# A change to a kernel

A Trainium2 kernel in raw Bass. Each change is traced through the code before it is run; then its result is given, and at the end why.

## The inputs

From the reference program:

~~~python
kernel_name = 'mk_audio_tower_d1_tok_audfeat2048_r4_5bfe39'
~~~

The reference program's inputs, by name, type and shape:

~~~text
x: float32 [64, 750, 1]
L0_tok_W: float32 [512, 128]
L0_tok_b: float32 [512]
L0_attn_Wq: float32 [512, 512]
L0_attn_Wk: float32 [512, 128]
L0_attn_Wv: float32 [512, 128]
L0_attn_Wo: float32 [512, 512]
L0_ffn_gate_w: float32 [8, 512]
L0_ffn_gate_bias: float32 [8]
L0_ffn_shared_gw: float32 [1408, 512]
L0_ffn_shared_dw: float32 [512, 704]
L0_ffn_up_w: float32 [8, 704, 512]
L0_ffn_down_w: float32 [8, 512, 352]
~~~

## The kernel

This version passes the check below. Parts that the changes do not touch are left out, as marked.

~~~python
from contextlib import ExitStack
import numpy as np
import concourse.bass as bass
from concourse import mybir
from concourse.alu_op_type import AluOpType as ALU
F32 = mybir.dt.float32
F32R = mybir.dt.float32r
BF16 = mybir.dt.bfloat16
I32 = mybir.dt.int32
U32 = mybir.dt.uint32
ACT = mybir.ActivationFunctionType
AX = mybir.AxisListType
P = 128
BATCH, SEQ = 64, 750
PATCH, STRIDE = 128, 64
NPOS = (SEQ - PATCH) // STRIDE + 1
TOK = BATCH * NPOS
D = 512
KC = D // P
TT = TOK // P
NKV, NGRP, HD = 4, 4, 32
THETA = 10000.0
QK = (NKV * NGRP + NKV) * HD
QKV = QK + NKV * HD
EPS = 1e-5
GB = 3
GQ = GB * NPOS
GK = 32
NG = -(-BATCH // GB)
TG = 4
AT = -(-NG // TG)
AG = [min(TG, NG - TG * a) for a in range(AT)]
TOKP = NG * GQ + GK
QROWS = NGRP * GQ
NEG = -1e30
E = 8
H = 352
SH = 2
HC = [P, P, H - 2 * P]
UPW = KC * 2 * H
WA = UPW + 2 * D
SLOT = UPW + 3 * D
NSLOT = SH + E
NB = (2 * TOK + E * (P - 1)) // P
EARLY = 3
J0 = SH * EARLY
LATE = SH * (TT - EARLY)
TMIN = 2 * TOK // P
PROJ_SLOT, SCORE_SLOT = 4, 5
EARLY_SLOT = 8
PLACES = [4, 5, 6, 7, 8, 9, 2, 3]
WRAP = 6
HI_BITS = -4096
WCH = [2 * H] * KC + [D] * 3
W_SPLITS = [0, 2, 3, 2] + [0, 0, 1, 1, 2, 1] + [2]
assert sum(W_SPLITS) == SH * len(WCH)
C_ID, C_TRI, C_ONE, C_MASK = 0, P, 2 * P, 3 * P
C_REV = C_MASK + GK
C_THR = C_REV + E
C_BLK = C_THR + TT
C_HEAD = C_BLK + NB + 1
C_ROPE = C_HEAD + NKV
C_END = C_ROPE + TT * 2 * HD
def build(nc, xT, tok_w, tok_b, consts, wqkv, wo, gate_w, gate_b, wa, wb, out):
    x_disp = nc.dram_tensor("x_disp", [(NB + 1) * P, D], F32, kind="Internal").ap()
    y_disp = nc.dram_tensor("y_disp", [NB * P, D], F32, kind="Internal").ap()
    out_rows = out.rearrange("b n d -> (b n) d")
    ctx = ExitStack()
    with ctx:
        def sb(name, shape, dt=F32):
            return ctx.enter_context(nc.sbuf_tensor(name, shape, dt))
        def sem(name):
            return ctx.enter_context(nc.semaphore(name))
        AUX = 2 * WCH[0] + 3 * P
        with ExitStack() as first:
            split = [first.enter_context(nc.sbuf_tensor(f"split{s}", [P, SLOT], F32R)) for s in range(NSLOT)]
            split.append(first.enter_context(nc.sbuf_tensor("split_aux", [P, AUX], F32R)))
        shared_w = sb("shared_w", [P, SH * SLOT])
        expert_w = sb("expert_w", [P, E * SLOT])
        aux = sb("aux", [P, AUX])
        def f32(o, n, rows=P):
            for t, start in ((aux, NSLOT * SLOT), (expert_w, SH * SLOT), (shared_w, 0)):
                if o >= start:
                    return t[0:rows, o - start:o - start + n]
        def parts(o, n, rows=P):
            s = min(o // SLOT, NSLOT)
            return split[s][0:rows, o - s * SLOT:o - s * SLOT + n]
# ... lines 88 to 109 left out
        slot_i = sb("slot_i", [P, 2, TT], I32)
        wtop = sb("wtop", [P, 2, TT])
        blk = sb("blk", [1, NB + 1], I32)
        place = sb("place", [1, NB + 1], I32)
        trip = sb("trip", [1, 2], I32)
        ps = ctx.enter_context(nc.psum_tensor("ps", [P, 8, 512], F32))
# ... lines 116 to 123 left out
        def front(n):
            at[0] += n
            return f32(at[0] - n, n)
        def start(s):
            assert at[0] <= s * SLOT
            at[0] = s * SLOT
        start(PROJ_SLOT)
        wqkv_sb = front(KC * QKV).rearrange("p (k n) -> p k n", k=KC)
        praw = front(NPOS * BATCH)
        pT = front(TOK)
        ropeA, ropeB = praw, pT
        start(SCORE_SLOT)
        QT = front(NGRP * TOKP)
        KD = [front(TG * P) for _ in range(2)]
        start(SCORE_SLOT + 1)
        VD, VB = ([front(TG * P) for _ in range(2)] for _ in range(2))
        wo_sb = front(NGRP * D).rearrange("p (g n) -> p g n", g=NGRP)
        start(SCORE_SLOT + 2)
        xnT = front(KC * TOKP).rearrange("p (k t) -> p k t", k=KC)
        yT = xnT
        PT = [front(TG * QROWS) for _ in range(2)]
        start(EARLY_SLOT)
        tokw = front(D)
        tokb = front(D)
        rope = front(TT * 2 * HD).rearrange("p (i c d) -> p i c d", i=TT, c=2)
        qkv = [front(QKV) for _ in range(2)]
        at[0] = EARLY_SLOT * SLOT + EARLY * 2 * D
        KT = front(TOKP)
        start(NSLOT - 1)
        VT = front(TOKP)
        xn = front(TT * D).rearrange("p (i d) -> p i d", i=TT)
        prob_at = at[0]
        prob = [front(TG * P) for _ in range(2)]
        assert at[0] <= NSLOT * SLOT
        at[0] = prob_at
        def routing(n):
            return front(n)
        sc, sbias, t0, t1, sel1, sel2, msel, pos = (routing(TT * E) for _ in range(8))
        m1, m2, r1, r2, wsum = (routing(TT) for _ in range(5))
        cnt, nblk, incl, base0 = (routing(E) for _ in range(4))
        over = routing(E * TT)
        baseT = routing(TT * E)
        blkc = routing((NB + 1) * E)
        blkf = routing(NB + 1)
        slotf = routing(2 * TT)
        assert at[0] <= NSLOT * SLOT
        yg = f32(6 * SLOT, 2 * TT * D).rearrange("p (c i d) -> p c i d", c=2, i=TT)
        def x_at(i):
            if i < EARLY:
                return EARLY_SLOT * SLOT + i * 2 * D
            return wtmp_at if i == EARLY else EARLY_SLOT * SLOT
        def xh(i):
            return parts(x_at(i), D).rearrange("p (k t) -> p k t", k=KC)
        def xl(i):
            return parts(x_at(i) + D, D).rearrange("p (k t) -> p k t", k=KC)
        hh = parts(hT_at, 3 * P)
        hl_at = wtmp_at + 2 * D
        hl = parts(hl_at, 3 * P)
        assert hl_at + 3 * P <= hT_at
        def tmp(late, n):
            return (xb if late else yb)[:, 0:n]
        lo_early, lo_late = (2, 3), (4, 5)
        def wchunk(s, n, view):
            return view(s * SLOT + sum(WCH[:n]), WCH[n], HC[2] if n == len(WCH) - 1 else P)
        l_x, l_tokw, l_tokb, l_cst, l_rope = (sem(n) for n in ("l_x", "l_tokw", "l_tokb", "l_cst", "l_rope"))
        l_qkv, l_wo, l_gate = sem("l_qkv"), sem("l_wo"), sem("l_gate")
        l_slot = [sem(f"l_slot{s}") for s in range(NSLOT)]
        l_again = sem("l_again0"), sem("l_again1")
        zeroed, scattered, xb_loaded = sem("zeroed"), sem("scattered"), sem("xb_loaded")
        experts_loaded = sem("experts_loaded")
        all_stored = sem("all_stored")
        y_stored, out_stored = sem("y_stored"), sem("out_stored")
        gathered = [sem(f"gathered{i}") for i in range(TT)]
        (tok_done, xnT_ps, qk_done, ropeT_ps, s_done, vB_ps, pT_ps, pv_done, wo_done, x2T_ps,
         logit_done, rank_done, xbT_ps) = (sem(n) for n in (
             "tok_done", "xnT_ps", "qk_done", "ropeT_ps", "s_done", "vB_ps", "pT_ps", "pv_done", "wo_done",
             "x2T_ps", "logit_done", "rank_done", "xbT_ps"))
        (bf_ready, xnT_ready, qkT_ready, v_ready, exp_done, yT_ready, x2T_ready, sig_done, xbT_ready) = (
            sem(n) for n in ("bf_ready", "xnT_ready", "qkT_ready", "v_ready", "exp_done", "yT_ready", "x2T_ready",
                             "sig_done", "xbT_ready"))
        (patch_ready, tok_used, stats_ready, xn_ready, rope_ready, kd_ready, vb_ready, sub_done, rden_ready, pT_ready,
         resid_done, xn2_ready, sel_ready, slot_ready, blk_ready, out_ready, dve_step) = (sem(n) for n in (
             "patch_ready", "tok_used", "stats_ready", "xn_ready", "rope_ready", "kd_ready", "vb_ready", "sub_done",
             "rden_ready", "pT_ready", "resid_done", "xn2_ready", "sel_ready", "slot_ready", "blk_ready", "out_ready", "dve_step"))
        const_ready, zero_ready, pad_ready, rstd_ready, qkr_ready, vd_ready, prob_ready, pool_step = (sem(n) for n in (
            "const_ready", "zero_ready", "pad_ready", "rstd_ready", "qkr_ready", "vd_ready", "prob_ready", "pool_step"))
        def pair(name):
            return [sem(name), sem("late_" + name)]
        g_done, u_done, hT_ps, y_done = pair("g_done"), pair("u_done"), pair("hT_ps"), pair("y_done")
        silu_done, hT_ready = pair("silu_done"), pair("hT_ready")
        h_done, y_used = pair("h_done"), pair("y_used")
        htmp_ready, hl_ready = pair("htmp_ready"), pair("hl_ready")
        wtmp_ready, xtmp_ready, xl_ready = (sem(n) for n in ("wtmp_ready", "xtmp_ready", "xl_ready"))
        wl_ready = [sem(f"wl_ready{s}") for s in range(SH)]
        wh_ready, xh_ready = sem("wh_ready"), sem("xh_ready")
        two_through = sem("two_through")
        late_wl_ready = sem("late_wl_ready")
        def proj_bank(i):
            return (4, 6, 0)[i % 3]
        def tiles_of(a):
            return min(TT, -(-(TG * (a + 1) * GQ + GK) // P))
        def up(s, k, half):
            return parts(s * SLOT + (2 * k + half) * H, H)
        def down(s, c):
            return parts(s * SLOT + UPW + c * D, D, HC[c])
        block = ctx.enter_context(nc.Block())
        @block.sync
        def _(sp):
            sp.dma_start(praw.rearrange("p (n b) -> p n b", n=NPOS),
                         bass.AP(xT.tensor, 0, [[BATCH, P], [STRIDE * BATCH, NPOS], [1, BATCH]])).then_inc(l_x, 16)
            sp.dma_start(tokb, bass.AP(tok_b.tensor, 0, [[0, P], [1, D]])).then_inc(l_tokb, 16)
            sp.dma_start(wqkv_sb, wqkv).then_inc(l_qkv, 16)
            sp.dma_start(gw[:], gate_w).then_inc(l_gate, 16)
            sp.dma_start(gb[:], bass.AP(gate_b.tensor, 0, [[0, P], [1, E]])).then_inc(l_gate, 16)
            def load_slot(s, w):
                sp.dma_start(f32(s * SLOT, WA), wa[w]).then_inc(l_slot[s], 16)
                sp.dma_start(f32(s * SLOT + WA, D, HC[2]), wb[w]).then_inc(l_slot[s], 16)
            def load_experts(first, last):
                for e in range(first, last):
                    load_slot(PLACES[e], SH + e)
            load_slot(0, 0)
            sp.dma_start(wo_sb, wo).then_inc(l_wo, 16)
            load_slot(1, 1)
            sp.wait_ge(zero_ready, 1)
            sp.dma_start(x_disp.rearrange("(b p) d -> p b d", p=P),
                         bass.AP(xb, 0, [[D, P], [0, NB + 1], [1, D]])).then_inc(zeroed, 16)
            sp.dma_start(y_disp[TMIN * P:, :].rearrange("(b p) d -> p b d", p=P),
                         bass.AP(xb, 0, [[D, P], [0, NB - TMIN], [1, D]])).then_inc(zeroed, 16)
            sp.wait_ge(ropeT_ps, TT)
            load_experts(0, 1)
            sp.wait_ge(s_done, AT)
            load_experts(1, 2)
            sp.wait_ge(wo_done, TT)
            load_experts(2, PLACES.index(EARLY_SLOT))
            sp.wait_ge(scattered, 2 * TT * 16)
            sp.wait_ge(blk_ready, 1)
            sp.dma_start(xb[:], x_disp[0:P, :]).then_inc(xb_loaded, 16)
            sp.wait_ge(u_done[0], J0)
            load_experts(PLACES.index(EARLY_SLOT), WRAP)
            last_b = sp.value_load(trip[0:1, 0:1], min_val=TMIN - 1, max_val=NB - 1)
            def load_x(b):
                sp.wait_ge(xbT_ps, b)
                sp.dma_start(xb[:], x_disp[bass.ds(b * P, P), :]).then_inc(xb_loaded, 16)
            def store_y(b):
                sp.wait_ge(y_used[0], b + (EARLY + 1))
                sp.dma_start(y_disp[bass.ds(b * P, P), :], yb[:]).then_inc(y_stored, 16)
            load_x(1)
            sp.wait_ge(y_done[0], EARLY)
            load_experts(WRAP, E)
            load_x(2)
            with sp.Fori(3, last_b + 2) as b:
                load_x(b)
                store_y(b - 3)
            store_y(last_b - 1)
            store_y(last_b)
            sp.wait_ge(y_stored, last_b * 16 + 16)
            sp.sem_inc(all_stored, 1)
            for i in range(TT):
                sp.wait_ge(out_ready, i + 1)
                sp.dma_start(out_rows[i * P:(i + 1) * P, :], hres[:, i, :]).then_inc(out_stored, 16)
            sp.wait_ge(out_stored, TT * 16)
        @block.tensor
        def _(pe):
            mm = nc.tensor.matmul
            def transposes(dst, srcs, ident_ap):
                for o, src in zip(dst, srcs):
                    last = nc.tensor.transpose(o, src, ident_ap)
                return last
            pe.wait_ge(patch_ready, 1)
            pe.wait_ge(l_tokw, 16)
            for i in range(TT):
                if i >= 2:
                    pe.wait_ge(tok_used, i - 1)
                mm(ps[:, i % 2, :], pT[:, i * P:(i + 1) * P], tokw, start=True, stop=True).then_inc(tok_done, 1)
            def norm_T(i):
                pe.wait_ge(xn_ready, i + 1)
                pe.wait_ge(l_cst, 16)
                if i >= 2:
                    pe.wait_ge(xnT_ready, i - 1)
                b = 2 + i % 2
                transposes([ps[:, b, k * P:(k + 1) * P] for k in range(KC)],
                           [xn[:, i, k * P:(k + 1) * P] for k in range(KC)], ident).then_inc(xnT_ps, 1)
            def project(i):
                pe.wait_ge(xnT_ready, i + 1)
                pe.wait_ge(l_qkv, 16)
                if i == 2:
                    pe.wait_ge(tok_used, TT)
                if i >= 3:
                    pe.wait_ge(qkT_ready, i - 2)
                b = proj_bank(i)
                for c in range(2):
                    for k in range(KC):
                        last = mm(ps[:, b + c, 0:QKV // 2], xnT[:, k, i * P:(i + 1) * P],
                                  wqkv_sb[:, k, c * (QKV // 2):(c + 1) * (QKV // 2)], start=(k == 0), stop=(k == KC - 1))
                last.then_inc(qk_done, 1)
            def rope_T(i):
                pe.wait_ge(qkr_ready, i + 1)
                pe.wait_ge(v_ready, i + 1)
                b = proj_bank(i)
                r = qkv[i % 2]
                transposes([ps[:, b + c // 4, (c % 4) * P:(c % 4 + 1) * P] for c in range(6)],
                           [r[:, c * P:(c + 1) * P] for c in range(6)], ident).then_inc(ropeT_ps, 1)
            def scores(a):
                n = AG[a] * P
                if a >= 2:
                    pe.wait_ge(sub_done, a - 1)
                mm(ps[0:QROWS, a % 2, 0:n], identb[0:QROWS, 0:QROWS],
                   maskb[0:QROWS, :].unsqueeze(1).to_broadcast([QROWS, AG[a] * NKV, GK]), start=True, stop=False)
                pe.wait_ge(kd_ready, a + 1)
                for j in range(AG[a]):
                    t = (TG * a + j) * GQ
                    last = mm(ps[0:QROWS, a % 2, j * P:(j + 1) * P], QT[:, t * NGRP:(t + GQ) * NGRP], KD[a % 2][:, j * P:(j + 1) * P],
                              start=False, stop=(j == AG[a] - 1))
                last.then_inc(s_done, 1)
            def value_blocks(a):
                pe.wait_ge(vd_ready, a + 1)
                if a >= 1:
                    pe.wait_ge(vb_ready, a)
                transposes([ps[:, 2, j * P:(j + 1) * P] for j in range(AG[a])],
                           [VD[a % 2][:, j * P:(j + 1) * P] for j in range(AG[a])], ident).then_inc(vB_ps, 1)
            def prob_T(a):
                pe.wait_ge(prob_ready, a + 1)
                if a >= 2:
                    pe.wait_ge(pT_ready, a - 1)
                transposes([ps[:, 4 + a % 2, j * QROWS:(j + 1) * QROWS] for j in range(AG[a])],
                           [prob[a % 2][0:QROWS, j * P:(j + 1) * P] for j in range(AG[a])],
                           ident[0:QROWS, 0:QROWS]).then_inc(pT_ps, 1)
            def prob_v(a):
                pe.wait_ge(pT_ready, a + 1)
                pe.wait_ge(vb_ready, a + 1)
                if a >= 1:
                    pe.wait_ge(yT_ready, a)
                for j in range(AG[a]):
                    c = slice(j * QROWS, (j + 1) * QROWS)
                    last = mm(ps[:, 6, c], VB[a % 2][:, j * P:(j + 1) * P], PT[a % 2][:, c], start=True, stop=True)
                last.then_inc(pv_done, 1)
            def out_proj(i):
                pe.wait_ge(yT_ready, min(i + 2, AT))
                pe.wait_ge(l_wo, 16)
                pe.wait_ge(resid_done, i) if i >= 1 else pe.wait_ge(xnT_ready, TT)
                for g in range(NGRP):
                    last = mm(ps[:, 3, :], yT[:, g, i * P:(i + 1) * P], wo_sb[:, g, :],
                              start=(g == 0), stop=(g == NGRP - 1))
                last.then_inc(wo_done, 1)
            def norm2_T(i):
                pe.wait_ge(xn2_ready, i + 1)
                if i >= 1:
                    pe.wait_ge(x2T_ready, i)
                transposes([ps[:, 7, k * P:(k + 1) * P] for k in range(KC)],
                           [xn[:, i, k * P:(k + 1) * P] for k in range(KC)], ident).then_inc(x2T_ps, 1)
            norm_T(0)
            for i in range(TT + 1):
                if i + 1 < TT:
                    norm_T(i + 1)
                if i >= 2:
                    rope_T(i - 2)
                if i < TT:
                    project(i)
            pe.wait_ge(bf_ready, 1)
            pe.wait_ge(xnT_ready, TT)
            pe.wait_ge(qkT_ready, tiles_of(1))
            scores(0)
            value_blocks(0)
            scores(1)
            value_blocks(1)
            rope_T(TT - 1)
            pe.wait_ge(qkT_ready, TT)
            for a in range(AT):
                if a + 2 < AT:
                    scores(a + 2)
                prob_T(a)
                if a >= 2:
                    out_proj(a - 2)
                prob_v(a)
                if a + 2 < AT:
                    value_blocks(a + 2)
                if a >= 3:
                    norm2_T(a - 3)
            out_proj(TT - 1)
            norm2_T(TT - 2)
            def logits(i):
                if i == 0:
                    pe.wait_ge(l_gate, 32)
                    pe.wait_ge(yT_ready, AT)
                pe.wait_ge(x2T_ready, i + 1)
                for k in range(KC):
                    last = mm(ps[:, 6, i * E:(i + 1) * E], xn2T[:, k, i * P:(i + 1) * P], gw[:, k, :],
                              start=(k == 0), stop=(k == KC - 1))
                last.then_inc(logit_done, 1)
            def ranks():
                pe.wait_ge(sel_ready, 1)
                mm(ps[:, 7, 0:TT * E], tri, msel, start=True, stop=True)
                mm(ps[:, 7, TT * E:2 * TT * E], ones, msel, start=True, stop=True).then_inc(rank_done, 1)
            def gate_up(ph, half, xk, w):
                for k in range(KC):
                    last = mm(ps[:, half, 0:H], xk(k), w(k, half), start=(k == 0), stop=(k == KC - 1))
                last.then_inc((u_done if half else g_done)[ph], 1)
            def hidden_T(ph, j):
                for c in range(3):
                    last = nc.tensor.transpose(ps[:, 4, c * P:(c + 1) * P], hg[:, c * P:(c + 1) * P], ident)
                last.then_inc(hT_ps[ph], 1)
            def down_proj(ph, j, w):
                pe.wait_ge(hT_ready[ph], j + 1)
                for c in range(3):
                    last = mm(ps[:, 5, :], hT[0:HC[c], c, :], w(c), start=(c == 0), stop=(c == 2))
                last.then_inc(y_done[ph], 1)
            def block_T(b):
                pe.wait_ge(xb_loaded, (b + 1) * 16)
                transposes([ps[:, 7, k * P:(k + 1) * P] for k in range(KC)],
                           [xb[:, k * P:(k + 1) * P] for k in range(KC)], ident).then_inc(xbT_ps, 1)
            def split_product(o, x_hi, x_lo, w_hi, w_lo, first, final):
                mm(o, x_hi, w_hi, start=first, stop=False)
                mm(o, x_hi, w_lo, start=False, stop=False)
                return mm(o, x_lo, w_hi, start=False, stop=final)
            def shared_gate_up(ph, j, half):
                i, s = j // SH + EARLY * ph, j % SH
                lo = (lo_early, lo_late)[ph][s]
                if half == 0 and s == 0:
                    pe.wait_ge(xh_ready, i + 1)
                    pe.wait_ge(xl_ready, i + 1)
                for k in range(KC):
                    last = split_product(ps[:, half, 0:H], xh(i)[:, k, :], xl(i)[:, k, :], up(s, k, half),
                                         up(lo, k, half), k == 0, k == KC - 1)
                last.then_inc((u_done if half else g_done)[ph], 1)
            def shared_down(ph, j):
                s = j % SH
# ... lines 450 to 460 left out
            pe.wait_ge(sub_done, AT)
            for j in range(J0):
                if j < SH:
                    pe.wait_ge(wh_ready, (j + 1) * len(WCH))
# ... lines 465 to 483 left out
            def entry(table, b, n):
                return pe.value_load(table[0:1, b:b + 1] if isinstance(b, int) else table[0:1, bass.ds(b, 1)],
                                     min_val=0, max_val=n)
            def expert_up(s):
                return lambda k, half: expert_w[:, bass.ds(s * SLOT + (k * 2 * H + half * H), H)]
            def expert_down(s):
                return lambda c: expert_w[0:HC[c], bass.ds(s * SLOT + (UPW + c * D), D)]
            def expert_step(b, tail):
                e, w = entry(blk, b, E - 1), expert_up(entry(place, b, E - 1))
                pe.wait_ge(experts_loaded, e + 1)
                pe.wait_ge(xbT_ready, b + 1)
                pe.wait_ge(h_done[0], b + J0)
                gate_up(0, 0, lambda k: xbT[:, k, :], w)
                hidden_T(0, b + (J0 - 1))
                gate_up(0, 1, lambda k: xbT[:, k, :], w)
                block_T(b + 1)
                tail()
            def expert_tail(b):
                w = expert_down(entry(place, b, E - 1))
                pe.wait_ge(y_used[0], b + EARLY)
                down_proj(0, b + J0, w)
            pe.wait_ge(slot_ready, 1)
            block_T(0)
            pe.wait_ge(blk_ready, 1)
            expert_step(0, lambda: shared_down(0, J0 - 1))
            last_b = pe.value_load(trip[0:1, 0:1], min_val=TMIN - 1, max_val=NB - 1)
            with pe.Fori(1, last_b + 1) as b:
                expert_step(b, lambda: expert_tail(b - 1))
            pe.wait_ge(late_wl_ready, SH * len(WCH))
            for j in range(LATE):
                pe.wait_ge(h_done[0], last_b + (J0 + 1)) if j == 0 else pe.wait_ge(h_done[1], j)
                shared_gate_up(1, j, 0)
                hidden_T(0, last_b + J0) if j == 0 else hidden_T(1, j - 1)
                shared_gate_up(1, j, 1)
                if j == 0:
                    expert_tail(last_b)
                    pe.wait_ge(y_used[0], last_b + (EARLY + 1))
                else:
                    shared_down(1, j - 1)
# ... lines 523 to 526 left out
        def _(act):
# ... lines 528 to 534 left out
            def norm_T(i):
                act.wait_ge(xnT_ps, i + 1)
                copy(xnT[:, :, i * P:(i + 1) * P], ps[:, 2 + i % 2, :].rearrange("p (k t) -> p k t", k=KC))\
                    .then_inc(xnT_ready, 1)
            def rope_T(i):
                act.wait_ge(ropeT_ps, i + 1)
                b = proj_bank(i)
                copy(QT[:, i * P * NGRP:(i + 1) * P * NGRP].rearrange("p (t g) -> p g t", g=NGRP),
                     ps[:, b, :].rearrange("p (g t) -> p g t", g=NGRP))
                copy(KT[:, i * P:(i + 1) * P], ps[:, b + 1, 0:P])
                copy(VT[:, i * P:(i + 1) * P], ps[:, b + 1, P:2 * P]).then_inc(qkT_ready, 1)
            def values(i):
                act.wait_ge(rope_ready, i + 1)
                if i >= 2:
                    act.wait_ge(ropeT_ps, i - 1)
                copy(qkv[i % 2][:, QK:], ps[:, proj_bank(i) + 1, QK - QKV // 2:QKV // 2]).then_inc(v_ready, 1)
            def weights_hi(n):
                act.wait_ge(wl_ready[n // len(WCH)], n % len(WCH) + 1)
                o, t = wchunk(n // len(WCH), n % len(WCH), parts), wtmp[n % 2]
                copy(o, t[0:o.shape[0], 0:o.shape[1]]).then_inc(wh_ready, 1)
# ... lines 555 to 568 left out
            def exps(a):
                n = AG[a] * P
                act.wait_ge(sub_done, a + 1)
                p = prob[a % 2][0:QROWS, 0:n]
                nc.scalar.activation(p, p, ACT.Exp).then_inc(exp_done, 1)
            def values_out(a):
                act.wait_ge(pv_done, a + 1)
                t = TG * a * GQ
                o = yT[:, :, t:t + AG[a] * GQ]
                copy(o, ps[:, 6, 0:AG[a] * QROWS].rearrange("p (t g) -> p g t", g=NGRP)).then_inc(yT_ready, 1)
            def norm2_T(i):
                act.wait_ge(x2T_ps, i + 1)
                copy(xn2T[:, :, i * P:(i + 1) * P], ps[:, 7, :].rearrange("p (k t) -> p k t", k=KC))\
                    .then_inc(x2T_ready, 1)
            def value_blocks(a):
                act.wait_ge(vB_ps, a + 1)
                if a >= 2:
                    act.wait_ge(pv_done, a - 1)
                copy(VB[a % 2][:, 0:AG[a] * P], ps[:, 2, 0:AG[a] * P]).then_inc(vb_ready, 1)
            def rows_hi(i):
                act.wait_ge(xtmp_ready, i + 1)
                copy(xh(i).rearrange("p k t -> p (k t)"), tmp(i == TT - 1, D)).then_inc(xh_ready, 1)
# ... lines 591 to 612 left out
            def silu(ph, j):
                act.wait_ge(g_done[ph], j + 1)
                nc.scalar.activation(hg[:, 0:H], ps[:, 0, 0:H], ACT.Silu).then_inc(silu_done[ph], 1)
            def hidden_T(j):
                act.wait_ge(hT_ps[0], j + 1)
                copy(hT.rearrange("p c t -> p (c t)"), ps[:, 4, 0:3 * P]).then_inc(hT_ready[0], 1)
            def hidden_hi(ph, j):
                act.wait_ge(htmp_ready[ph], j + 1)
                copy(hh, tmp(ph, 3 * P)).then_inc(hT_ready[ph], 1)
            def shared_silu(ph, j):
                if j > 0:
                    act.wait_ge(hT_ps[ph], j)
                silu(ph, j)
                if j > 0:
                    hidden_hi(ph, j - 1)
            def block_T(b):
                act.wait_ge(xbT_ps, b + 1)
                copy(xbT[:], ps[:, 7, :].rearrange("p (k t) -> p k t", k=KC)).then_inc(xbT_ready, 1)
# ... lines 631 to 634 left out
            act.wait_ge(logit_done, TT)
            nc.scalar.activation(sc, ps[:, 6, 0:TT * E], ACT.Sigmoid).then_inc(sig_done, 1)
            for j in range(2, J0):
                shared_silu(0, j)
            block_T(0)
            shared_silu(0, J0)
            block_T(1)
            last_b = act.value_load(trip[0:1, 0:1], min_val=TMIN - 1, max_val=NB - 1)
            with act.Fori(1, last_b + 1) as b:
                hidden_T(b + (J0 - 1))
                silu(0, b + J0)
                block_T(b + 1)
            hidden_T(last_b + J0)
            shared_silu(1, 0)
            rows_hi(TT - 1)
# ... lines 650 to 654 left out
        def _(dve):
            v = nc.vector
            steps = [0]
            def link(ins):
                steps[0] += 1
                ins.then_inc(dve_step, 1)
                dve.wait_ge(dve_step, steps[0])
# ... lines 662 to 664 left out
            def mean_var(i):
                link(v.bn_stats(stats[:, i % 2, :], hres[:, i, :]))
                v.bn_aggr(mv[:, i, :], stats[:, i % 2, :]).then_inc(stats_ready, 1)
            def embed(i):
                dve.wait_ge(tok_done, i + 1)
                if i == 0:
                    dve.wait_ge(l_tokb, 16)
                v.tensor_tensor(hres[:, i, :], ps[:, i % 2, :], tokb, ALU.add).then_inc(tok_used, 1)
                dve.wait_ge(tok_used, i + 1)
                mean_var(i)
            def normed(i, nth, done):
                dve.wait_ge(rstd_ready, nth + 1)
                v.tensor_scalar(xn[:, i, :], hres[:, i, :], mv[:, i, 0:1], rstd[:, i:i + 1],
                                ALU.subtract, ALU.mult).then_inc(done, 1)
            def rotate(i):
                dve.wait_ge(qk_done, i + 1)
# ... lines 681 to 686 left out
                def table(c, d0, d1, h):
                    return rope[:, i, c, d0:d1].unsqueeze(1).to_broadcast([P, h, d1 - d0])
                for c, h0, h1 in ((0, 0, n), (1, n, QK // HD)):
                    h = h1 - h0
                    src = ps[:, b + c, 0:h * HD].rearrange("p (h d) -> p h d", d=HD)
                    A, B = (x[:, h0 * HD:h1 * HD].rearrange("p (h d) -> p h d", d=HD) for x in (ropeA, ropeB))
                    v.tensor_tensor(A, src, table(0, 0, HD, h), ALU.mult)
                    v.tensor_tensor(B[:, :, 0:half], src[:, :, half:HD], table(1, 0, half, h), ALU.mult)
                    last = v.tensor_tensor(B[:, :, half:HD], src[:, :, 0:half], table(1, half, HD, h), ALU.mult)
                last.then_inc(rope_ready, 1)
            embed(0)
# ... lines 698 to 721 left out
            def split_rows(i):
                dve.wait_ge(x2T_ready, i + 1)
                if i >= 1:
                    dve.wait_ge(xh_ready, i)
                    dve.wait_ge(xl_ready, i)
                x, t = xn2T[:, :, i * P:(i + 1) * P], tmp(i == TT - 1, D).rearrange("p (k t) -> p k t", k=KC)
                v.tensor_scalar(t.bitcast(I32), x.bitcast(I32), HI_BITS, None, ALU.bitwise_and).then_inc(xtmp_ready, 1)
                dve.wait_ge(xtmp_ready, i + 1)
                v.tensor_tensor(xl(i), x, t, ALU.subtract).then_inc(xl_ready, 1)
# ... lines 731 to 734 left out
            def spread_k(a):
                n, t = AG[a], TG * a * GQ
                dve.wait_ge(qkT_ready, tiles_of(a))
                if a >= 2:
                    dve.wait_ge(s_done, a - 1)
                src = bass.AP(KT.tensor, KT.offset + t, [list(KT.ap[0]), [GQ, n], [0, NKV], [1, GK]])
                v.tensor_tensor(KD[a % 2][:, 0:n * P].rearrange("p (j n k) -> p j n k", j=n, k=GK), src, head_mask(n),
                                ALU.mult).then_inc(kd_ready, 1)
            def head_mask(n):
                return bass.AP(headm.tensor, headm.offset, [list(headm.ap[0]), [0, n], [1, NKV], [0, GK]])
            def cols(x):
                return x.rearrange("p (c k) -> p c k", k=GK)
            def soft_a(a):
                n = AG[a] * NKV
                dve.wait_ge(s_done, a + 1)
                s = cols(ps[0:QROWS, a % 2, 0:n * GK])
                link(v.tensor_reduce(nmax[0:QROWS, a % 2, 0:n], s, AX.X, ALU.max))
                if a >= 2:
                    dve.wait_ge(pT_ps, a - 1)
                v.tensor_tensor(cols(prob[a % 2][0:QROWS, 0:n * GK]), s,
                                nmax[0:QROWS, a % 2, 0:n].unsqueeze(2).to_broadcast([QROWS, n, GK]),
                                ALU.subtract).then_inc(sub_done, 1)
            def soft_b(a):
                n = AG[a] * NKV
                dve.wait_ge(exp_done, a + 1)
                p = cols(prob[a % 2][0:QROWS, 0:n * GK])
                link(v.tensor_reduce(esum[0:QROWS, a % 2, 0:n], p, AX.X, ALU.add))
                v.reciprocal(rden[0:QROWS, a % 2, 0:n], esum[0:QROWS, a % 2, 0:n]).then_inc(rden_ready, 1)
            def prob_T(a):
                dve.wait_ge(pT_ps, a + 1)
                if a >= 2:
                    dve.wait_ge(pv_done, a - 1)
                v.tensor_copy(PT[a % 2][:, 0:AG[a] * QROWS], ps[:, 4 + a % 2, 0:AG[a] * QROWS]).then_inc(pT_ready, 1)
            def residual(i):
                dve.wait_ge(wo_done, i + 1)
                v.tensor_tensor(hres[:, i, :], ps[:, 3, :], hres[:, i, :], ALU.add).then_inc(resid_done, 1)
                dve.wait_ge(resid_done, i + 1)
                mean_var(i)
            dve.wait_ge(pad_ready, 1)
            spread_k(0)
            spread_k(1)
            rotate(TT - 1)
            soft_a(0)
            spread_k(2)
            soft_a(1)
            soft_b(0)
            soft_b(1)
            for a in range(AT):
                prob_T(a)
                if a + 2 < AT:
                    soft_a(a + 2)
                    if a + 3 < AT:
                        spread_k(a + 3)
                    soft_b(a + 2)
                if a >= 2:
                    residual(a - 2)
                split_weights(W_SPLITS[TT - 1 + a])
                if a >= 2:
                    normed(a - 2, TT + a - 2, xn2_ready)
                if a >= 4:
                    split_rows(a - 4)
            residual(TT - 1)
            normed(TT - 1, 2 * TT - 1, xn2_ready)
            split_rows(AT - 4)
            split_weights(W_SPLITS[-1])
            def grid(x):
                return x.rearrange("p (i e) -> p i e", e=E)
            def over_experts(x):
                return x.unsqueeze(2).to_broadcast([P, TT, E])
            def over_tiles(x):
                return x.unsqueeze(1).to_broadcast([P, TT, E])
            def hidden(ph, j):
                dve.wait_ge(u_done[ph], j + 1)
                dve.wait_ge(silu_done[ph], j + 1)
                v.tensor_tensor(hg[:, 0:H], ps[:, 1, 0:H], hg[:, 0:H], ALU.mult).then_inc(h_done[ph], 1)
            def split_hidden(ph, j):
                dve.wait_ge(hT_ps[ph], j + 1)
                if j >= 1:
                    dve.wait_ge(hT_ready[ph], j)
                    dve.wait_ge(hl_ready[ph], j)
                else:
                    dve.wait_ge(xh_ready, (EARLY + 1, TT)[ph])
                    dve.wait_ge(xl_ready, (EARLY + 1, TT)[ph])
                h, t = ps[:, 4, 0:3 * P], tmp(ph, 3 * P)
                v.tensor_scalar(t.bitcast(I32), h.bitcast(I32), HI_BITS, None, ALU.bitwise_and)\
                    .then_inc(htmp_ready[ph], 1)
                dve.wait_ge(htmp_ready[ph], j + 1)
                v.tensor_tensor(hl, h, t, ALU.subtract).then_inc(hl_ready[ph], 1)
            def shared_y(ph, i):
                dve.wait_ge(y_done[ph], i + 1)
                t = i + EARLY * ph
                v.tensor_tensor(hres[:, t, :], ps[:, 5, :], hres[:, t, :], ALU.add).then_inc(y_used[ph], 1)
            def expert_y(b, stored):
                dve.wait_ge(y_done[0], b + (EARLY + 1))
                dve.wait_ge(y_stored, stored)
                v.tensor_copy(yb[:], ps[:, 5, :]).then_inc(y_used[0], 1)
            hidden(0, 0)
            split_rows(EARLY)
            split_hidden(0, 0)
            hidden(0, 1)
            dve.wait_ge(sig_done, 1)
            link(v.tensor_tensor(grid(sbias), grid(sc), over_tiles(gb[:]), ALU.add))
            for sel, m, r in ((sel1, m1, r1), (sel2, m2, r2)):
                link(v.tensor_reduce(m, grid(sbias), AX.X, ALU.max))
                link(v.tensor_tensor(grid(t0), grid(sbias), over_experts(m), ALU.is_equal))
                link(v.tensor_tensor(grid(t0), grid(t0), over_tiles(rev), ALU.mult))
                link(v.tensor_reduce(r, grid(t0), AX.X, ALU.max))
                link(v.tensor_tensor(grid(sel), over_tiles(rev), over_experts(r), ALU.is_equal))
                if sel is sel1:
                    link(v.scalar_tensor_tensor(out=sbias, in0=sel1, scalar=NEG, in1=sbias, op0=ALU.mult, op1=ALU.add))
            v.tensor_tensor(msel, sel1, sel2, ALU.add).then_inc(sel_ready, 1)
            split_hidden(0, 1)
            hidden(0, 2)
            shared_y(0, 0)
            dve.wait_ge(rank_done, 1)
            tot = ps[:, 7, TT * E:2 * TT * E]
            link(v.tensor_reduce(cnt, tot.rearrange("p (i e) -> p e i", e=E), AX.X, ALU.add))
            ov = over.rearrange("p (e i) -> p e i", i=TT)
            link(v.tensor_tensor(ov, cnt.unsqueeze(2).to_broadcast([P, E, TT]),
                                 thr.unsqueeze(1).to_broadcast([P, E, TT]), ALU.is_gt))
            link(v.tensor_reduce(nblk, ov, AX.X, ALU.add))
            link(v.tensor_tensor_scan(incl, cst[:, C_ONE:C_ONE + E], nblk, 0.0, ALU.mult, ALU.add))
            link(v.tensor_tensor(base0, incl, nblk, ALU.subtract))
            bt = grid(baseT)
            link(v.tensor_scalar(bt[:, 0, :], base0, float(P), None, ALU.mult))
            for i in range(1, TT):
                link(v.tensor_tensor(bt[:, i, :], bt[:, i - 1, :], grid(tot)[:, i - 1, :], ALU.add))
            link(v.tensor_tensor(pos, ps[:, 7, 0:TT * E], baseT, ALU.add))
            for t, sel, c in ((t0, sel1, 0), (t1, sel2, 1)):
                link(v.tensor_tensor(t, pos, sel, ALU.mult))
                link(v.tensor_reduce(slotf[:, c * TT:(c + 1) * TT], grid(t), AX.X, ALU.add))
            v.tensor_copy(slot_i[:].rearrange("p c i -> p (c i)"), slotf).then_inc(slot_ready, 1)
            split_hidden(0, 2)
            hidden(0, 3)
            bc = blkc.rearrange("p (b e) -> p b e", e=E)[0:1]
            link(v.tensor_tensor(bc, incl[0:1].unsqueeze(1).to_broadcast([1, NB + 1, E]),
                                 blki[0:1].unsqueeze(2).to_broadcast([1, NB + 1, E]), ALU.is_le))
            link(v.tensor_reduce(blkf[0:1], bc, AX.X, ALU.add))
            link(v.tensor_scalar(blkf[0:1], blkf[0:1], float(E - 1), None, ALU.min))
            link(v.tensor_copy(blk[:], blkf[0:1]))
            link(v.tensor_scalar(blkc[0:1, 0:NB + 1], blkf[0:1], float(WRAP), float(PLACES[WRAP] - PLACES[0] - WRAP),
                                 ALU.is_ge, ALU.mult))
            link(v.scalar_tensor_tensor(out=place[:], in0=blkf[0:1], scalar=float(PLACES[0] - SH), in1=blkc[0:1, 0:NB + 1],
                                        op0=ALU.add, op1=ALU.add))
            link(v.tensor_scalar(trip[0:1, 1:2], incl[0:1, 1:2], float(EARLY), None, ALU.add))
            v.tensor_scalar(trip[0:1, 0:1], incl[0:1, E - 1:E], -1.0, None, ALU.add).then_inc(blk_ready, 1)
            for t, sel, c in ((t0, sel1, 0), (t1, sel2, 1)):
                link(v.tensor_tensor(t, sc, sel, ALU.mult))
                link(v.tensor_reduce(wtop[:, c, :], grid(t), AX.X, ALU.add))
            link(v.tensor_tensor(wsum, wtop[:, 0, :], wtop[:, 1, :], ALU.add))
            link(v.reciprocal(wsum, wsum))
            link(v.tensor_tensor(wtop[:], wtop[:], wsum.unsqueeze(1).to_broadcast([P, 2, TT]), ALU.mult))
            split_hidden(0, 3)
            for j in range(4, J0):
                hidden(0, j)
                if j % SH == 0:
                    shared_y(0, j // SH - 1)
                split_hidden(0, j)
            hidden(0, J0)
            shared_y(0, EARLY - 1)
            dve.wait_ge(blk_ready, 1)
            last_b = dve.value_load(trip[0:1, 0:1], min_val=TMIN - 1, max_val=NB - 1)
            hidden(0, J0 + 1)
            dve.wait_ge(y_done[0], EARLY + 1)
            v.tensor_copy(yb[:], ps[:, 5, :]).then_inc(y_used[0], 1)
            with dve.Fori(2, last_b + 1) as b:
                hidden(0, b + J0)
                expert_y(b - 1, (b - 1) * 16)
            hidden(1, 0)
            expert_y(last_b, last_b * 16)
            def combine(i):
                for c in range(2):
                    ins = v.scalar_tensor_tensor(out=hres[:, i, :], in0=yg[:, c, i, :], scalar=wtop[:, c, i:i + 1],
                                                 in1=hres[:, i, :], op0=ALU.mult, op1=ALU.add)
                    if c == 0 or i == TT - 1:
                        link(ins)
                    else:
                        ins.then_inc(out_ready, 1)
            dve.wait_ge(xbT_ps, last_b + 2)
            split_rows(TT - 1)
            for j in range(1, LATE):
                split_hidden(1, j - 1)
                hidden(1, j)
                if j % SH == 0:
                    shared_y(1, j // SH - 1)
            split_hidden(1, LATE - 1)
            dve.wait_ge(y_used[0], EARLY)
            if LATE > SH:
                dve.wait_ge(y_used[1], LATE // SH - 1)
            for i in range(TT):
                dve.wait_ge(gathered[i], 32)
                combine(i)
            dve.wait_ge(y_done[1], LATE // SH)
            v.tensor_tensor(hres[:, TT - 1, :], ps[:, 5, :], hres[:, TT - 1, :], ALU.add).then_inc(out_ready, 1)
        @block.gpsimd
        def _(pool):
            g = nc.gpsimd
            steps = [0]
            g.memset(halfneg[:], -0.5).then_inc(const_ready, 1)
            g.memset(xb[:], 0.0).then_inc(zero_ready, 1)
            g.memset(hg[:, H:3 * P], 0.0)
            g.memset(QT[:, NGRP * TOK:NGRP * TOKP], 0.0)
            g.memset(KT[:, TOK:TOKP], 0.0)
            g.memset(VT[:, TOK:TOKP], 0.0).then_inc(pad_ready, 1)
            pool.wait_ge(const_ready, 1)
            def inv_std(i, nth):
                pool.wait_ge(stats_ready, nth + 1)
                g.tensor_scalar(rstd[:, i:i + 1], mv[:, i, 1:2], EPS, None, ALU.add).then_inc(pool_step, 1)
                steps[0] += 1
                pool.wait_ge(pool_step, steps[0])
                g.tensor_tensor(rstd[:, i:i + 1], rstd[:, i:i + 1], halfneg[:], ALU.pow).then_inc(rstd_ready, 1)
            def rotate(i):
                pool.wait_ge(rope_ready, i + 1)
                if i >= 2:
                    pool.wait_ge(ropeT_ps, i - 1)
                g.tensor_tensor(qkv[i % 2][:, 0:QK], ropeA, ropeB, ALU.add).then_inc(qkr_ready, 1)
            for i in range(TT):
                inv_std(i, i)
            def split_weights(m):
                for n in range(chunks[0], min(chunks[0] + m, len(WCH))):
                    pool.wait_ge(wtmp_ready, n + 1)
                    w = wchunk(0, n, f32)
                    g.tensor_tensor(wchunk(lo_early[0], n, parts), w, wtmp[n % 2][0:w.shape[0], 0:w.shape[1]],
                                    ALU.subtract).then_inc(wl_ready[0], 1)
                chunks[0] += m
            chunks = [0]
            for i in range(TT - 1):
                rotate(i)
                split_weights(W_SPLITS[i])
            def spread_v(a):
                n, t = AG[a], TG * a * GQ
                pool.wait_ge(qkT_ready, tiles_of(a))
                if a >= 2:
                    pool.wait_ge(vB_ps, a - 1)
                src = bass.AP(VT.tensor, VT.offset + t, [list(VT.ap[0]), [GQ, n], [0, NKV], [1, GK]])
                own = bass.AP(headm.tensor, headm.offset, [list(headm.ap[0]), [0, n], [1, NKV], [0, GK]])
                g.tensor_tensor(VD[a % 2][:, 0:n * P].rearrange("p (j n k) -> p j n k", j=n, k=GK), src, own,
                                ALU.mult).then_inc(vd_ready, 1)
            def normalise(a):
                n = AG[a] * NKV
                pool.wait_ge(rden_ready, a + 1)
                p = prob[a % 2][0:QROWS, 0:n * GK].rearrange("p (c k) -> p c k", k=GK)
                g.tensor_tensor(p, p, rden[0:QROWS, a % 2, 0:n].unsqueeze(2).to_broadcast([QROWS, n, GK]), ALU.mult)\
                    .then_inc(prob_ready, 1)
            pool.wait_ge(pad_ready, 1)
            pool.wait_ge(l_cst, 16)
            spread_v(0)
            spread_v(1)
            rotate(TT - 1)
            normalise(0)
            normalise(1)
            for a in range(AT):
                if a + 2 < AT:
                    spread_v(a + 2)
                    normalise(a + 2)
                if a >= 2:
                    inv_std(a - 2, TT + a - 2)
            inv_std(TT - 1, 2 * TT - 1)
            pool.wait_ge(zeroed, 32)
            pool.wait_ge(slot_ready, 1)
            for c in range(2):
                for i in range(TT):
                    g.indirect_dma_start(out=x_disp, out_offset=bass.IndirectOffsetOnAxis(
                        ap=slot_i[:, c, i:i + 1].bitcast(U32), axis=0), in_=xn[:, i, :], in_offset=None)\
                        .then_inc(scattered, 16)
            for s in PLACES:
                pool.wait_ge(l_slot[s], 32)
                pool.sem_inc(experts_loaded, 1)
            units = pool.value_load(trip[0:1, 1:2], min_val=EARLY, max_val=EARLY + NB)
            pool.wait_ge(y_done[0], units)
            pool.sem_inc(two_through, 1)
            pool.wait_ge(two_through, 1)
            pool.wait_ge(wh_ready, SH * len(WCH))
            loads = [(s, n) for s in range(SH) for n in range(len(WCH))]
            def load_again(i):
                s, n = loads[i]
                w, c0 = wchunk(lo_late[s], n, f32), sum(WCH[:n])
                src = wb[s] if n == len(WCH) - 1 else wa[s][:, c0:c0 + WCH[n]]
                pool.dma_start(w, src).then_inc(l_again[i % 2], 16)
            load_again(0)
            for i, (s, n) in enumerate(loads):
                if i + 1 < len(loads):
# ... lines 1017 to 1046 left out
def kernel(x, L0_tok_W, L0_tok_b, L0_attn_Wq, L0_attn_Wk, L0_attn_Wv, L0_attn_Wo, L0_ffn_gate_w,
           L0_ffn_gate_bias, L0_ffn_shared_gw, L0_ffn_shared_dw, L0_ffn_up_w, L0_ffn_down_w):
    import concourse.bacc as bacc
    from concourse.bass_utils import run_bass_kernel_spmd
    a = {n: np.asarray(v) for n, v in dict(
# ... lines 1052 to 1054 left out
    def chunks(m):
        return m.reshape(-1, P, m.shape[1]).transpose(1, 0, 2)
# ... lines 1057 to 1070 left out
    for name, v in ins:
        v = np.ascontiguousarray(v)
        arrays[name + "_in"] = v
        args.append(nc.dram_tensor(name + "_in", v.shape, mybir.dt.from_np(v.dtype), kind="ExternalInput").ap())
    out = nc.dram_tensor("out_0", (BATCH, NPOS, D), F32, kind="ExternalOutput").ap()
# ... lines 1076 to 1079 left out
~~~

## The check

Each version is built for the chip and then run in the instruction-level simulator with its race detector on. The run must end, and the outputs must be finite and agree with the reference within bounds. A version can fail by a data race, a semaphore race, a deadlock, NaN or inf, wrong values, a read of memory that it has not written, or a refusal by the build. The simulator fills memory that was never written with NaN and refuses most reads of bytes that still belong to an earlier tile. The race detector takes semaphore waits and drains, with what follows from them, as order. Queue order serves between TensorE's matmuls and transposes, except in the row-tile case below; on another engine it does not order a compute instruction's write after an earlier compute instruction's read, whatever the distance. It also counts as data races, when nothing orders them, two engines on one PSUM bank and 32-partition quadrant, reads included; two matmuls from different row tiles of one tiling mode into one bank and quadrant; and two Pool instructions in which different Q7 cores both read or both write the same 16 partitions, the cores being counted from each operand's start partition. A wait on an engine's compute instruction covers its earlier compute instructions. Most reads of SBUF or PSUM bytes last written under another tensor's name are refused, padding included.

## Change 1, to the kernel above

~~~diff
--- before.py
+++ after.py
@@ -258,8 +258,7 @@
             sp.wait_ge(scattered, 2 * TT * 16)
             sp.wait_ge(blk_ready, 1)
             sp.dma_start(xb[:], x_disp[0:P, :]).then_inc(xb_loaded, 16)
-            sp.wait_ge(u_done[0], J0)
-            load_experts(PLACES.index(EARLY_SLOT), WRAP)
+            load_experts(5, 6)
             last_b = sp.value_load(trip[0:1, 0:1], min_val=TMIN - 1, max_val=NB - 1)
             def load_x(b):
                 sp.wait_ge(xbT_ps, b)
@@ -268,10 +267,17 @@
                 sp.wait_ge(y_used[0], b + (EARLY + 1))
                 sp.dma_start(y_disp[bass.ds(b * P, P), :], yb[:]).then_inc(y_stored, 16)
             load_x(1)
+            sp.wait_ge(u_done[0], J0)
+            load_experts(4, 5)
+            load_x(2)
             sp.wait_ge(y_done[0], EARLY)
-            load_experts(WRAP, E)
-            load_x(2)
-            with sp.Fori(3, last_b + 2) as b:
+            load_experts(6, 7)
+            load_x(3)
+            store_y(0)
+            load_experts(7, 8)
+            load_x(4)
+            store_y(1)
+            with sp.Fori(5, last_b + 2) as b:
                 load_x(b)
                 store_y(b - 3)
             store_y(last_b - 1)
@@ -866,6 +872,12 @@
             v.tensor_copy(slot_i[:].rearrange("p c i -> p (c i)"), slotf).then_inc(slot_ready, 1)
             split_hidden(0, 2)
             hidden(0, 3)
+            for t, sel, c in ((t0, sel1, 0), (t1, sel2, 1)):
+                link(v.tensor_tensor(t, sc, sel, ALU.mult))
+                link(v.tensor_reduce(wtop[:, c, :], grid(t), AX.X, ALU.add))
+            link(v.tensor_tensor(wsum, wtop[:, 0, :], wtop[:, 1, :], ALU.add))
+            link(v.reciprocal(wsum, wsum))
+            link(v.tensor_tensor(wtop[:], wtop[:], wsum.unsqueeze(1).to_broadcast([P, 2, TT]), ALU.mult))
             bc = blkc.rearrange("p (b e) -> p b e", e=E)[0:1]
             link(v.tensor_tensor(bc, incl[0:1].unsqueeze(1).to_broadcast([1, NB + 1, E]),
                                  blki[0:1].unsqueeze(2).to_broadcast([1, NB + 1, E]), ALU.is_le))
@@ -878,12 +890,6 @@
                                         op0=ALU.add, op1=ALU.add))
             link(v.tensor_scalar(trip[0:1, 1:2], incl[0:1, 1:2], float(EARLY), None, ALU.add))
             v.tensor_scalar(trip[0:1, 0:1], incl[0:1, E - 1:E], -1.0, None, ALU.add).then_inc(blk_ready, 1)
-            for t, sel, c in ((t0, sel1, 0), (t1, sel2, 1)):
-                link(v.tensor_tensor(t, sc, sel, ALU.mult))
-                link(v.tensor_reduce(wtop[:, c, :], grid(t), AX.X, ALU.add))
-            link(v.tensor_tensor(wsum, wtop[:, 0, :], wtop[:, 1, :], ALU.add))
-            link(v.reciprocal(wsum, wsum))
-            link(v.tensor_tensor(wtop[:], wtop[:], wsum.unsqueeze(1).to_broadcast([P, 2, TT]), ALU.mult))
             split_hidden(0, 3)
             for j in range(4, J0):
                 hidden(0, j)
~~~

### Trace

1. The diff, hunk by hunk.
- Hunk 1 (sync): the wait `u_done[0] >= J0` before experts 4 and 5 goes. `load_experts(5, 6)` (slot 9, `l_slot[9]`) now follows `blk_ready`.
- Hunk 2 (sync): `u_done[0] >= J0` and expert 4 (slot 8) follow `load_x(1)`. Then come `load_x(2)`, `y_done[0] >= 3`, expert 6 (slot 2), `load_x(3)`, `store_y(0)`, expert 7 (slot 3), `load_x(4)`, `store_y(1)`, and the loop from 5.
- Hunks 3 and 4 (vector): the `wtop` block, on `t0`, `t1`, `sc`, `sel1`, `sel2`, `wsum`, moves from behind `blk_ready` to before `bc`.

2. Constants: NPOS 10, TOK 640, TT 5, J0 6, LATE 4, NB 17, TMIN 10, so `last_b` is 9 to 16. SLOT is 2816 + 1536 = 4352. TOKP is 22*30 + 32 = 692.

3. What lives in slot 9? After `start(NSLOT - 1)`: VT 692, xn 2560, then prob 1024, up to 4276. Routing reuses prob's place: `sc`, `sel1`, `wsum`, `incl`, `blkf` and the rest. Each needs its last access before the slot 9 load.

4. xn: the scatters read it, and `sp.wait_ge(scattered, 2 * TT * 16)` is 160, the full count of ten DMAs. PE's transposes of xn precede the rank matmuls, which vector awaits by `rank_done` before `blk_ready`. VT: Pool's `spread_v` raises `vd_ready`, awaited by PE before those matmuls, and ACT's VT copies raise `qkT_ready`. The prob writers and readers end in `prob_ready` and `pT_ps`, on the same chain. These are closed without `u_done`.

5. Routing: ACT's write of `sc` is ordered by `dve.wait_ge(sig_done, 1)`. PE reads `msel` before `rank_done`. In the old order vector read `sc`, `sel1`, `sel2` and wrote `t0`, `t1`, `wsum` after `blk_ready`. Does any such access remain? After the new `blk_ready` the vector code touches hg, yb, xb, xn2T, hl, x tiles, hres, yg, `trip`, `wtop` and PSUM. `wtop` is its own tensor by `sb("wtop", ...)`. The last routing read is `incl` by the instruction that increments `blk_ready`, and earlier ones are linked. No routing access is left behind the load.

6. Moved block neighbours: `t0` and `t1` were last read by the linked reduces into `slotf`. Each new producer is linked before its reader, `wsum` included. `bc` then starts on other bytes. `link` counts on trace order, so `dve_step` values stay consistent. It adds no cross-engine wait before `blk_ready`, only delay.

7. Could the shared experts' operands reach slot 9? Early x tiles are at 8*SLOT + 0..3071, KT at 3072..3763 of slot 8, low weights in slots 2 and 3. The definitions of `wtmp_at` and `hT_at` are left out, but the AUX size 2*704 + 384 and the assertion `hl_at + 3 * P <= hT_at` fit aux. Slot 9 is free of them on the printed lines.

8. Slot 8 keeps `sp.wait_ge(u_done[0], J0)`: six up halves complete means the early x tiles are read. Slots 2 and 3 still come behind `y_done[0] >= 3`, after the last early down product.

9. Is there a cycle? `load_x(1)` needs `xbT_ps >= 1`, from `block_T(0)` before `expert_step(0)`. `load_x(2)` needs 2: `block_T(1)` sits before `shared_down(0, J0 - 1)` and awaits `xb_loaded >= 32`, given by `load_x(1)`. Then `y_done >= 3` follows in that tail.
`load_x(3)` needs `block_T(2)` in step 1, which awaits 48, given. `store_y(0)` needs `y_used >= 4`, from the tail of step 1. `load_x(4)` needs `block_T(3)` in step 2, awaiting 64, given; `store_y(1)` needs 5, from vector's b = 2 with `y_stored >= 16`.

10. Could an early block need an unloaded expert? Pool counts `PLACES` in order, so expert 5 early merely waits behind expert 4. Before expert 6 only block 0 must run; it has expert 6 only if every token picks 6 and 7. Before expert 7, blocks 0 and 1 must run. An expert takes at most 640 rows, so the other 640 fill at least five blocks ahead of expert 7. Only an absurd routing stalls.

11. Loop range: 5..last_b+1 with `store_y(2)` to `store_y(last_b - 2)`, then the last two. Stores 0 and 1 are peeled, loads 3 and 4 too. No block is lost or doubled; `last_b >= 9` keeps the loop non-empty.

12. xb at `load_x(2)`: overwritten only after `xbT_ps >= 2`, PE's completed read. Late `tmp` use of xb still follows `last_b + 2`.

13. Weighing: the riskiest access is the slot 9 load over routing data, closed by moving the `wtop` block ahead of `blk_ready`. The interleaving closes by the counts of step 9. The forecast is a pass, with residual doubt in the left-out lines.

Verdict before the run: it passes the check (chance of passing: 88 in 100).

### Result

The version passed the check.

## Why change 1 passed

A near version failed with a data race:

~~~text
RaceCondition: Single-core race (core 0)
WRITE(expert_w) without proper synchronization with prior op READ(expert_w) which is DVE instruction #187, but this WRITE is only synchronized with DVE instructions through #184. The current op is SDMA packets on HWDGE queue of SP (qSPDynamicHW) engines 0,1,2,3,4,5,6,7,8,9,10,11,12,13,14,15 (#21 on engine 0).
Prior Instruction I-1876 : DVE TensorTensor wait:S[dve_step]>=58 out=[dt.float32@expert_w_set+33836:[[34816, 128], [1, 40]]] in=[dt.float32@expert_w_set+33716:[[34816, 128], [1, 40]], dt.float32@expert_w_set+33916:[[34816, 128], [1, 40]]] op=AluOpType.mult  update:S[dve_step]++1
[cut]
~~~

From that version to this one:

~~~diff
--- before.py
+++ after.py
@@ -873,4 +873,10 @@
             split_hidden(0, 2)
             hidden(0, 3)
+            for t, sel, c in ((t0, sel1, 0), (t1, sel2, 1)):
+                link(v.tensor_tensor(t, sc, sel, ALU.mult))
+                link(v.tensor_reduce(wtop[:, c, :], grid(t), AX.X, ALU.add))
+            link(v.tensor_tensor(wsum, wtop[:, 0, :], wtop[:, 1, :], ALU.add))
+            link(v.reciprocal(wsum, wsum))
+            link(v.tensor_tensor(wtop[:], wtop[:], wsum.unsqueeze(1).to_broadcast([P, 2, TT]), ALU.mult))
             bc = blkc.rearrange("p (b e) -> p b e", e=E)[0:1]
             link(v.tensor_tensor(bc, incl[0:1].unsqueeze(1).to_broadcast([1, NB + 1, E]),
@@ -885,10 +891,4 @@
             link(v.tensor_scalar(trip[0:1, 1:2], incl[0:1, 1:2], float(EARLY), None, ALU.add))
             v.tensor_scalar(trip[0:1, 0:1], incl[0:1, E - 1:E], -1.0, None, ALU.add).then_inc(blk_ready, 1)
-            for t, sel, c in ((t0, sel1, 0), (t1, sel2, 1)):
-                link(v.tensor_tensor(t, sc, sel, ALU.mult))
-                link(v.tensor_reduce(wtop[:, c, :], grid(t), AX.X, ALU.add))
-            link(v.tensor_tensor(wsum, wtop[:, 0, :], wtop[:, 1, :], ALU.add))
-            link(v.reciprocal(wsum, wsum))
-            link(v.tensor_tensor(wtop[:], wtop[:], wsum.unsqueeze(1).to_broadcast([P, 2, TT]), ALU.mult))
             split_hidden(0, 3)
             for j in range(4, J0):
~~~

The place most easily broken is slot 9. `load_experts(5, 6)` writes it right after `sp.wait_ge(blk_ready, 1)`, and the routing tensors live there. With SLOT 4352, slot 9 starts at 30464 in `expert_w`. VT and xn take 3252, so `sc` is at 33716, `t1` at 33836 and `sel2` at 33916.

The near version's message names exactly those offsets: DVE instruction #187 is `t1 = sc * sel2` of the `wtop` block. There the block followed the instruction that raises `blk_ready`, so the SP DMA was synchronised "only ... through #184". The first DMA of the slot covers 30464 to 34303, so it hits these bytes.

In this version the block stands before `bc`. Every routing access then precedes `v.tensor_scalar(trip[0:1, 0:1], ...).then_inc(blk_ready, 1)`, and a wait on an engine's compute instruction covers its earlier compute instructions (the check's rule). Vector touches no slot 9 routing tensor after it.

In the earlier kernel, `sp.wait_ge(u_done[0], J0)` held the load back. It likely covered the late block through `hidden(0, 4)` and `h_done`, but PE's wait there is in left-out lines.

On a chip. No chip run of this version is shown, and a pass in the simulator leaves that open.

The trace in hindsight. The forecast was right, and step 5 decided it: it asked whether any routing access is left after the new `blk_ready` and found none. The near version's race confirms that this was the deciding danger. Step 5 overstates one detail: not every earlier routing read is linked, since the read of `sel1` and `sel2` into `msel` and the copy of `slotf` into `slot_i` raise `sel_ready` and `slot_ready` instead. They still precede the instruction that raises `blk_ready`, so its conclusion stands. The counts of steps 2, 3, 9, 10 and 11 hold on recount. Step 7, and step 8 for the count `y_done[0] >= 3`, rest partly on left-out lines; the pass settles them for this run only. The routing case of step 10, block 0 on expert 6, would stall, but the earlier kernel loads expert 6 behind the same `y_done[0]` wait, so the change does not add it (not run).

To carry over. When a DMA load into a reused slot is moved to an earlier semaphore, list every tensor carved from that slot and check that its last read and write on each engine, and by each DMA, are ordered before the instruction that raises that semaphore or are covered by another wait ahead of the load.
